# A change to a kernel

A Trainium2 kernel in raw Bass. Each change is traced through the code before it is run; then its result is given, and at the end why.

## The inputs

From the reference program:

~~~python
kernel_name = 'mk_gnn_resnorm_d1_gnn_r8_5acdc9'
~~~

The reference program's inputs, by name, type and shape:

~~~text
x: float32 [12500, 256]
src: int32 [200000]
dst: int32 [200000]
L0_gnn_Wk: float32 [256, 256]
L0_gnn_bk: float32 [256]
L0_gnn_Wq: float32 [256, 256]
L0_gnn_bq: float32 [256]
L0_gnn_Wv: float32 [256, 256]
L0_gnn_bv: float32 [256]
L0_gnn_Wa: float32 [256, 256]
L0_gnn_ba: float32 [256]
L0_gnn_rel_att: float32 [8, 32, 32]
L0_gnn_rel_msg: float32 [8, 32, 32]
L0_gnn_rel_pri: float32 [8]
L0_gnn_skip: float32 []
~~~

## The kernel

This version passes the check below. Parts that the changes do not touch are left out, as marked.

~~~python
from contextlib import ExitStack
import math
import concourse.bass as bass
from concourse import mybir
ALU = mybir.AluOpType
ACT = mybir.ActivationFunctionType
AX = mybir.AxisListType
F32 = mybir.dt.float32
I32 = mybir.dt.int32
P = 128
G = 17
C = P * G
BIG = 1e30
FAR = float(1 << 22)
# ... lines 15 to 21 stand in the diff
    def __init__(self, turn, off):
        self.turn, self.off, self.par = turn, off, off % 2
    def done(self, per=1, credit=0, back=0):
        return self.turn * (2 * per) + ((self.off + 1) * per + credit - back)
    def landed(self, per=16):
        return self.turn * per + (self.off // 2 + 1) * per
    def number(self):
        return self.turn * 2 + self.off
    def next(self):
        return Chunk(self.turn, self.off + 1)
    def prev(self):
        return Chunk(self.turn, self.off - 1)
def gnn_program(nc, x, src, dst, Wk, bk, Wq, bq, Wv, bv, Wa, ba, rel_att, rel_msg, rel_pri, skip, out):
    N, D = x.shape
    E = src.shape[0]
# ... lines 37 to 49 stand in the diff
    NPAIR = -(-N // (2 * P))
    PL = NPAIR // 2
    assert NPAIR == 2 * PL + 1
    with ExitStack() as ctx:
        def sb(name, shape, dt=F32):
            return ctx.enter_context(nc.sbuf_tensor(name, shape, dt))
        def sem(name):
            return ctx.enter_context(nc.semaphore(name))
        kv_dram = nc.dram_tensor("kv_rows", (N, 2 * D), F32, kind="Internal").ap()
        src_pad = nc.dram_tensor("src_pad", (EP,), I32, kind="Internal").ap()
        dst_pad = nc.dram_tensor("dst_pad", (EP,), I32, kind="Internal").ap()
        bank = [ctx.enter_context(nc.psum_tensor(f"bank{i}", [P, 512], F32)) for i in range(8)]
        ps_t = bank[0:2]
        ps_q = bank[2:4]
        ps_agg = bank[4]
# ... lines 65 to 78 stand in the diff
        pcol = sb("pcol", [P, 2])
        wkv = sb("wkv", [P, 2, 2 * D])
        bkv = sb("bkv", [P, 2 * D])
        wq = sb("wq", [P, 2, D])
        bqb = sb("bqb", [P, D])
# ... lines 84 to 86 left out
        iota_n = sb("iota_n", [P, P])
        notlast = sb("notlast", [P, 1])
        notfirst = sb("notfirst", [P, 1])
# ... lines 90 to 103 left out
        nb_t = sb("nb_t", [P, SM])
        base_t = sb("base_t", [P, SM])
        nw_t = sb("nw_t", [P, SM])
# ... lines 107 to 109 left out
        xt = sb("xt", [P, 2, 2, D])
        xT = sb("xT", [P, 2, 512])
        kvs = sb("kvs", [P, 2, 2, 2 * D])
# ... lines 113 to 119 stand in the diff
        onehot = sb("onehot", [P, 2, G, P])
        onehotT = sb("onehotT", [P, 2, G, P])
        assert RC <= G * P
        cmp = onehotT[:, 0].rearrange("p g k -> p (g k)")
# ... lines 124 to 134 stand in the diff
        res = sb("res", [P, 2, D])
        prod = sb("prod", [P, 3, 2, D])
# ... lines 137 to 146 stand in the diff
        dab = sb("dab", [P, 2, H])
        ab = sb("ab", [P, 2, H])
        dexp = sb("dexp", [P, G, H])
        state = sb("state", [P, H, DK + 1])
        part = sb("part", [P, H, DK + 1])
# ... lines 152 to 183 left out
        kv_add = sem("kv_add")
        kv_out = [sem("kv_out0"), sem("kv_out1")]
        idx_in = sem("idx_in")
        xw_in = [sem("xw_in0"), sem("xw_in1")]
        e1_done = sem("e1_done")
        gat = [[sem(f"gat{b}_{q}") for q in range(NQ)] for b in range(2)]
        q_edge = sem("q_edge")
        q_used = sem("q_used")
        oh_ready = sem("oh_ready")
        oh_T = sem("oh_T")
        oh_Tc = sem("oh_Tc")
        mask_T = sem("mask_T")
        win_T = sem("win_T")
# ... lines 197 to 210 stand in the diff
        ab_ready = sem("ab_ready")
        w_ready = sem("w_ready")
        agg_done = sem("agg_done")
        agg_read = sem("agg_read")
# ... lines 215 to 218 left out
        yy_ready = sem("yy_ready")
        ln_step = sem("ln_step")
        rs_ready = sem("rs_ready")
        fin_done = sem("fin_done")
        out_done = sem("out_done")
        dstep = sem("dstep")
# ... lines 225 to 230 stand in the diff
        N_WTS = 16 * (4 + 4 + HPB + 1 + 2 * HPB)
        N_CONST = 12
        def rows2(t, base):
            d = t.shape[1]
            return bass.AP(t.tensor, base, [[2 * d, P], [d, 2], [1, d]])
# ... lines 236 to 239 left out
        def _(sp):
            sp.dma_start(row1[0:1, 0:ROWS], bass.AP(dst.tensor, 0, [[RC, 1], [RC, ROWS]]),
                         allow_slow_non_contiguous=True).then_inc(row_in, 16)
            for k, wm in enumerate((Wk, Wv, Wq, Wa)):
                sp.dma_start(wl[:, k], wm.rearrange("(a p) i -> p a i", p=P)).then_inc(wts_in, 16)
# ... lines 245 to 251 left out
            sp.dma_start(skc[:, 0:1], bass.AP(skip.tensor, 0, [[0, P], [1, 1]])).then_inc(wts_in, 16)
# ... lines 253 to 265 left out
            def load_tile(t, base):
                sp.wait_ge(x_T, t.done())
                sp.dma_start(xt[:, t.par], rows2(x, base)).then_inc(x_in[t.par], 16)
            def store_tile(t, base):
                sp.wait_ge(kv_add, t.done(credit=2))
                sp.dma_start(rows2(kv_dram, base), kvs[:, t.par]).then_inc(kv_out[t.par], 16)
# ... lines 272 to 287 left out
            def load_chunk(c, s):
                first = sp.value_load(base_i[0:1, bass.ds(s, 1)], min_val=0, max_val=EP - C - 2)
                second = sp.snap(first + 1)
                node = sp.value_load(nb_i[0:1, bass.ds(s + 1, 1)], min_val=0, max_val=(N - P) * D)
                sp.wait_ge(e1_done, c.done())
                sp.nop(nofuse=True)
                sp.dma_start(dst_l[:, c.par], bass.AP(dst_pad.tensor, first, [[G, P], [1, G + 2]]))\
# ... lines 295 to 301 stand in the diff
                node = sp.value_load(nb_i[0:1, bass.ds(s, 1)], min_val=0, max_val=(N - P) * D)
                sp.wait_ge(fin_done, c.done(credit=1))
                sp.nop(nofuse=True)
                sp.wait_ge(out_done, c.done(per=16, credit=32))
# ... lines 306 to 315 stand in the diff
            sp.nop(nofuse=True)
        @block.gpsimd
        def _(pool):
            step = [0]
            def link(ins):
                step[0] += 1
                ins.then_inc(pool_step, 1)
                pool.wait_ge(pool_step, step[0])
# ... lines 324 to 358 left out
            pool.indirect_dma_start(out=drow[:, :], out_offset=None,
                                    in_=dst.rearrange("(a b) -> a b", b=RC),
                                    in_offset=bass.IndirectOffsetOnAxis(ap=rowi[:, 0:1], axis=0),
                                    bounds_check=ROWS - 1, oob_is_err=False).then_inc(drow_in, 16)
            for b in range(2):
                pool.memset(kv[:, b], 0.0).then_inc(setup, 1)
            pool.wait_ge(kv_out[0], 16 * (PL + 2))
            pool.wait_ge(kv_out[1], 16 * (PL + 1))
# ... lines 367 to 384 stand in the diff
            pe.wait_ge(consts, N_CONST)
            pe.wait_ge(fold_in, 1)
            for k in range(4):
                for a in range(2):
                    r = rfold[:, k, a] if k < 3 else ident[:, :]
# ... lines 390 to 392 left out
                    last = nc.tensor.matmul(bank[2 * k + 1][:, a * P:(a + 1) * P], bwide[:, k, a], r,
                                            start=True, stop=True)
                last.then_inc(fold_mm, 1)
# ... lines 396 to 409 left out
            def project(t):
                pe.wait_ge(x_in[t.par], t.landed())
                pe.wait_ge(x_Tc, t.done())
                for j in range(2):
                    for kh in range(2):
                        last = nc.tensor.transpose(bank[0][:, (2 * j + kh) * P:(2 * j + kh + 1) * P],
                                                   xt[:, t.par, j, kh * P:(kh + 1) * P], ident[:, :])
                last.then_inc(x_T, 1)
                pe.wait_ge(x_Tc, t.done(credit=1))
                pe.wait_ge(kv_add, t.done())
                for j in range(2):
                    for kh in range(2):
                        last = nc.tensor.matmul(bank[2 + 2 * t.par + j][:, :],
                                                xT[:, t.par, (2 * j + kh) * P:(2 * j + kh + 1) * P],
                                                wkv[:, kh], start=(kh == 0), stop=(kh == 1))
                last.then_inc(kv_mm, 1)
# ... lines 426 to 430 left out
            pe.wait_ge(kv_add, 2 * PL + 3)
            def window_q(c):
                pe.wait_ge(xw_in[c.par], c.landed())
                pe.wait_ge(q_done, c.done(credit=1))
                for kh in range(2):
                    last = nc.tensor.transpose(ps_win[:, kh * P:(kh + 1) * P], xw[:, c.par, kh * P:(kh + 1) * P],
                                               ident[:, :])
                last.then_inc(win_T, 1)
                pe.wait_ge(win_Tc, c.done())
                for kh in range(2):
                    last = nc.tensor.matmul(ps_win[:, D:2 * D], xwT[:, kh * P:(kh + 1) * P], wq[:, kh],
                                            start=(kh == 0), stop=(kh == 1))
                last.then_inc(win_q, 1)
# ... lines 444 to 452 stand in the diff
                last.then_inc(q_edge, 1)
            def transpose_onehots(c, t):
# ... lines 455 to 460 stand in the diff
                                               onehot[:, c.par, g], ident[:, :])
                if t == NT - 1:
                    for m in range(2):
                        last = nc.tensor.transpose(ps_t[(c.par + t) % 2][0:H, (m + 2) * P:(m + 3) * P],
                                                   mlc[:, m], ident[:, :])
                last.then_inc(oh_T, 1)
            def finish_T(c):
                pe.wait_ge(tn_ready, c.done(credit=1))
                for kh in range(2):
                    last = nc.tensor.transpose(ps_fin[:, kh * P:(kh + 1) * P], tn[:, kh * P:(kh + 1) * P],
                                               ident[:, :])
                last.then_inc(tn_T, 1)
            def finish_mm(c):
                pe.wait_ge(tn_Tc, c.done(credit=1))
                for kh in range(2):
# ... lines 476 to 521 stand in the diff
        def _(act):
            act.wait_ge(wts_in, N_WTS)
            nc.scalar.activation(skc[:, 1:2], skc[:, 0:1], ACT.Exp, scale=-1.0).then_inc(skip_exp, 1)
            def copy_xT(t):
                act.wait_ge(x_T, t.done(credit=2))
                act.wait_ge(kv_mm, t.done())
                nc.scalar.activation(xT[:, t.par], bank[0][:, :], ACT.Copy).then_inc(x_Tc, 1)
# ... lines 529 to 532 left out
            def copy_xwT(c):
                act.wait_ge(win_T, c.done())
                nc.scalar.activation(xwT[:, :], ps_win[:, 0:D], ACT.Copy).then_inc(win_Tc, 1)
            def copy_onehotT(c, t):
                g0, gn = TGROUPS[t]
# ... lines 538 to 545 stand in the diff
                act.wait_ge(tn_T, c.done(credit=1))
                nc.scalar.activation(tT[:, :], ps_fin[:, 0:D], ACT.Copy).then_inc(tn_Tc, 1)
            def statistics(c):
                act.wait_ge(yy_ready, c.done(credit=1))
                nc.scalar.activation(scratch[:, :], yy[:, :], ACT.Copy, accum_out=ln[:, 0:1]).then_inc(ln_step, 1)
                act.wait_ge(ln_step, c.done(per=4, credit=1))
                nc.scalar.activation(ln[:, 1:2], ln[:, 0:1], ACT.Copy, scale=-1.0 / D).then_inc(ln_step, 1)
                act.wait_ge(ln_step, c.done(per=4, credit=2))
                nc.scalar.activation(scratch[:, :], yy[:, :], ACT.Square, bias=ln[:, 1:2],
                                     accum_out=ln[:, 2:3]).then_inc(ln_step, 1)
                act.wait_ge(ln_step, c.done(per=4, credit=3))
                nc.scalar.activation(ln[:, 3:4], ln[:, 2:3], ACT.Ln, bias=eps_c[:, :], scale=1.0 / D)\
                    .then_inc(ln_step, 1)
                act.wait_ge(ln_step, c.done(per=4, credit=4))
                nc.scalar.activation(ln[:, 4:5], ln[:, 3:4], ACT.Exp, scale=-0.5).then_inc(rs_ready, 1)
            copy_xwT(Chunk(0, 0))
# ... lines 562 to 581 stand in the diff
        def _(v):
            step = [0]
            def link(ins):
                step[0] += 1
                ins.then_inc(dve_setup, 1)
                v.wait_ge(dve_setup, step[0])
# ... lines 588 to 590 left out
            for k in range(4):
                for a in range(2):
                    link(v.tensor_copy(bwide[:, k, a], bcol[:, k, a:a + 1].to_broadcast([P, P])))
# ... lines 594 to 600 stand in the diff
            link(v.reciprocal(skc[:, 3:4], skc[:, 2:3]))
            link(v.tensor_scalar(skc[:, 4:5], skc[:, 3:4], -1.0, 2.0, ALU.mult, ALU.add))
            for k, (wt, off, bt) in enumerate(((wkv, 0, bkv), (wkv, D, bkv), (wq, 0, bqb), (wa, 0, bab))):
                v.wait_ge(fold_mm, k + 1)
                link(v.tensor_copy(wt[:, :, off:off + D], bank[2 * k][:, :].rearrange("p (a c) -> p a c", a=2)))
                if k < 3:
                    last = v.tensor_copy(bt[:, off:off + D], bank[2 * k + 1][:, 0:D])
                else:
                    last = v.tensor_scalar(bt[:, :], bank[2 * k + 1][:, 0:D], skc[:, 3:4], None, ALU.mult)
                last.then_inc(fold_cp, 1)
# ... lines 611 to 625 left out
            v.scalar_tensor_tensor(out=tcol[:, 2:3], in0=tcol[:, 9:10], scalar=float(RC), in1=tcol[:, 10:11],
                                   op0=ALU.mult, op1=ALU.add).then_inc(tab_in, 1)
# ... lines 628 to 632 left out
            v.tensor_scalar(tcol[:, 4:5], tcol[:, 11:12], 1.0, None, ALU.add).then_inc(tab_in, 1)
# ... lines 634 to 653 left out
            link(v.scalar_tensor_tensor(out=base_t[:, :], in0=iota_s[:, :], scalar=float(C), in1=bank[4][:, 0:SM],
                                        op0=ALU.mult, op1=ALU.add))
            link(v.tensor_copy(base_i[0:1, :], base_t[0:1, :]))
            link(v.memset(nb_i[0:1, 0:1], 0))
            link(v.tensor_scalar(nb_i[0:1, 1:SM + 1], nb_t[0:1, :], float(D), None, ALU.mult))
# ... lines 659 to 666 stand in the diff
            link(v.memset(ab[:, :, :], 0.0))
# ... lines 668 to 675 stand in the diff
                v.wait_ge(kv_mm, t.done(credit=2))
                v.wait_ge(kv_out[t.par], t.landed())
                for j in range(2):
                    last = v.tensor_tensor(kvs[:, t.par, j], bank[2 + 2 * t.par + j][:, :], bkv[:, :], ALU.add)
                last.then_inc(kv_add, 1)
# ... lines 681 to 684 left out
            def lapped(ins):
                count[0] += 1
                ins.then_inc(dstep, 1)
                return count[0]
            def settle(c, k):
                v.wait_ge(dstep, c.done(per=K_DVE, credit=STEPS0 + k, back=K_DVE))
            def dlink(c, ins):
                settle(c, lapped(ins))
# ... lines 693 to 725 stand in the diff
                v.wait_ge(q_edge, c.done(per=NQ, credit=q + 1, back=NQ))
                v.tensor_tensor(prod[:, q % 3, 0:gn], kv[:, c.par, g0:g0 + gn, 0:D],
                                ps_q[(c.par + q) % 2][:, 0:gn * D].rearrange("p (g d) -> p g d", d=D),
                                ALU.mult).then_inc(q_used, 1)
            def scores(c, q):
                g0, gn = PAIRS[q]
                v.wait_ge(q_used, c.done(per=NQ, credit=2 + q + 1, back=NQ))
# ... lines 733 to 743 stand in the diff
                dlink(at, v.scalar_tensor_tensor(out=zz[:, 0], in0=state[:, :, DK], scalar=0.0, in1=state[:, :, DK],
                                                 op0=ALU.is_equal, op1=ALU.add))
# ... lines 746 to 751 stand in the diff
                v.scalar_tensor_tensor(out=yy[:, :], in0=ps_fin[:, D:2 * D], scalar=skc[:, 3:4],
                                       in1=res[:, c.par], op0=ALU.mult, op1=ALU.add).then_inc(yy_ready, 1)
            def normalise(c, at):
                v.wait_ge(rs_ready, c.done(credit=1))
                lapped(v.tensor_scalar(ln[:, 5:6], ln[:, 2:3], 1.0 / D, EPS, ALU.mult, ALU.add))
                dlink(at, v.tensor_tensor(ln[:, 6:7], ln[:, 4:5], ln[:, 4:5], ALU.mult))
                dlink(at, v.scalar_tensor_tensor(out=ln[:, 7:8], in0=ln[:, 6:7], scalar=-0.5, in1=ln[:, 5:6],
                                                 op0=ALU.mult, op1=ALU.mult))
                dlink(at, v.scalar_tensor_tensor(out=ln[:, 8:9], in0=ln[:, 7:8], scalar=1.5, in1=ln[:, 4:5],
                                                 op0=ALU.add, op1=ALU.mult))
                v.tensor_scalar(outb[:, c.par], yy[:, :], ln[:, 1:2], ln[:, 8:9], ALU.add, ALU.mult)\
# ... lines 763 to 832 stand in the diff
NAMES = ["x", "src", "dst", "L0_gnn_Wk", "L0_gnn_bk", "L0_gnn_Wq", "L0_gnn_bq", "L0_gnn_Wv", "L0_gnn_bv",
         "L0_gnn_Wa", "L0_gnn_ba", "L0_gnn_rel_att", "L0_gnn_rel_msg", "L0_gnn_rel_pri", "L0_gnn_skip"]
def kernel(**inputs):
# ... lines 836 to 840 left out
    for name in NAMES:
# ... lines 842 to 844 left out
        args.append(nc.dram_tensor(name, a.shape, mybir.dt.from_np(a.dtype), kind="ExternalInput").ap())
# ... lines 846 to 848 left out
~~~

## The check

Each version is built for the chip and then run in the instruction-level simulator with its race detector on. The run must end, and the outputs must be finite and agree with the reference within bounds. A version can fail by a data race, a semaphore race, a deadlock, NaN or inf, wrong values, a read of memory that it has not written, or a refusal by the build. The simulator fills memory that was never written with NaN and refuses most reads of bytes that still belong to an earlier tile.

## Change 1, to the kernel above

~~~diff
--- before.py
+++ after.py
@@ -15,7 +15,6 @@
 EPS = 1e-5
 PAIRS = [(g, min(2, G - g)) for g in range(0, G, 2)]
 NQ = len(PAIRS)
-WGROUPS = [(0, 4), (4, 4), (8, 4), (12, 5)]
 TGROUPS = [(g, min(4, G - g)) for g in range(0, G, 4)]
 NT = len(TGROUPS)
 class Chunk:
@@ -37,13 +36,14 @@
     H, DK, _ = rel_att.shape
     HPB = P // DK
     assert D == 2 * P and H * DK == D and H == 8
-    NW = len(WGROUPS)
     W = -(-N // P)
     ROWS = 125
     RC = E // ROWS
     assert ROWS * RC == E and W + 1 <= P
     J = E // C + 1
     SM = 2 * ((W + J + 6) // 2)
+    WC = H * (DK + 1)
+    WX = WC + H + 1
     assert SM <= 512
     TAIL = 16 * (-(-(4 * C + 16) // 16))
     EP = 1 + E + TAIL
@@ -65,14 +65,13 @@
         ps_small = bank[5]
         ps_fin = bank[6]
         ps_win = bank[7]
-        MAXE = ps_small[:, 0:G * H]
-        TAILT = ps_small[0:H, 136:264]
-        CARRYT = ps_small[:, 264:392]
-        CARRY = CARRYT[:, 0:H]
-        NMAX = ps_small[:, 400:409]
+        TAILT = ps_small[0:H, 0:P]
+        HEADT = ps_small[0:H, P:2 * P]
+        CARRYT = [ps_small[:, (k + 2) * P:(k + 3) * P] for k in range(2)]
+        NMAX = ps_agg[:, WC:WX]
         ident = sb("ident", [P, P])
-        wv = sb("wv", [P, G, H, DK + 1])
-        wl = bass.AP(wv, 0, [[G * H * (DK + 1), P], [2 * D, 4], [D, 2], [1, D]])
+        wv = sb("wv", [P, G, WX])
+        wl = bass.AP(wv, 0, [[G * WX, P], [2 * D, 4], [D, 2], [1, D]])
         rfold = sb("rfold", [P, 3, 2, P])
         bcol = sb("bcol", [P, 4, 2])
         bwide = sb("bwide", [P, 4, 2, P])
@@ -113,7 +112,8 @@
         dst_l = sb("dst_l", [P, 2, G + 2], I32)
         src_l = sb("src_l", [P, 2, G], I32)
         rel = sb("rel", [P, 2, G + 2])
-        nbc = sb("nbc", [P, 2, 2])
+        nbc = sb("nbc", [P, 1])
+        nwc = sb("nwc", [P, 2])
         off_w = sb("off_w", [P, G])
         gidx = sb("gidx", [P, 2, G], I32)
         kv = sb("kv", [P, 2, G, 2 * D])
@@ -124,11 +124,14 @@
         drow = onehotT[:, 1].rearrange("p g k -> p (g k)").bitcast(I32)[:, 0:RC]
         same = sb("same", [P, G + 1])
         msk = sb("msk", [P, G + 1])
-        afwd = sb("afwd", [P, 2, H, G])
-        headm = sb("headm", [P, 2, G])
+        runs = sb("runs", [P, 2, H * G + 1])
+        headm = sb("headm", [P, 2, 2, G])
+        lastedge = sb("lastedge", [P, 2, G])
         lk = sb("lk", [P, 4])
         mlc = sb("mlc", [P, 2, H])
-        mlT = sb("mlT", [H, 2, 2, P])
+        mlT = sb("mlT", [H, 2, 1, P])
+        linkT = sb("linkT", [H, 2, P + 1])
+        passT = sb("passT", [H, 2, P])
         xw = sb("xw", [P, 2, D])
         xwT = sb("xwT", [P, D])
         qf = sb("qf", [P, 2, D])
@@ -137,10 +140,10 @@
         score = sb("score", [P, H, G])
         fmax = sb("fmax", [P, H, G])
         xs = sb("xs", [H, P + 1])
-        ut = sb("ut", [P, P])
-        tu = sb("tu", [P, H, G])
-        tl = sb("tl", [P, 2, H + 1, G])
-        mc = sb("mc", [P, H])
+        ys = sb("ys", [H, P + 1])
+        ut = sb("ut", [P, 2, P])
+        bmax = sb("bmax", [P, H, G])
+        tu = sb("tu", [P, 2, H, G])
         m4 = sb("m4", [P, 3, H])
         mrun = sb("mrun", [P, H])
         pres = sb("pres", [P, 1])
@@ -197,14 +200,12 @@
         win_Tc = sem("win_Tc")
         win_q = sem("win_q")
         q_done = sem("q_done")
+        res_done = sem("res_done")
+        masks_ready = sem("masks_ready")
         tail_ready = sem("tail_ready")
         tail_T = sem("tail_T")
         ut_ready = sem("ut_ready")
         carry_T = sem("carry_T")
-        tl_ready = sem("tl_ready")
-        nmax_mm = sem("nmax_mm")
-        mc_ready = sem("mc_ready")
-        maxe_mm = sem("maxe_mm")
         d_ready = sem("d_ready")
         ex_ready = sem("ex_ready")
         dab_ready = sem("dab_ready")
@@ -225,6 +226,9 @@
         def bc(ap, axis, n):
             shape = list(ap.shape)
             return ap.unsqueeze(axis).to_broadcast(shape[:axis] + [n] + shape[axis:])
+        def heads(ap):
+            dims = " ".join("abc"[:len(ap.shape) - 1])
+            return ap.rearrange(f"{dims} (h d) -> {dims} h d", h=H)
         def turns(eng):
             eng.wait_ge(tables, 1)
             return eng.value_load(cnt_i[0:1, 0:1], min_val=1, max_val=SM // 2 - 1)
@@ -295,7 +299,7 @@
                     .then_inc(idx_in, 16)
                 sp.dma_start(src_l[:, c.par], bass.AP(src_pad.tensor, second, [[G, P], [1, G]]))\
                     .then_inc(idx_in, 16)
-                sp.wait_ge(q_done, c.done())
+                sp.wait_ge(res_done, c.done())
                 sp.nop(nofuse=True)
                 sp.dma_start(xw[:, c.par], rows1(x, node)).then_inc(xw_in[c.par], 16)
             def store_window(c, s):
@@ -306,10 +310,11 @@
                 sp.nop(nofuse=True)
                 sp.dma_start(rows1(out, node), outb[:, c.par]).then_inc(out_done, 16)
             load_chunk(Chunk(0, 0), 0)
+            load_chunk(Chunk(0, 1), 1)
             with sp.Fori(0, n) as i:
                 for b in range(2):
                     c = Chunk(i, b)
-                    load_chunk(c.next(), 2 * i + b + 1)
+                    load_chunk(c.next().next(), 2 * i + b + 2)
                     store_window(c.prev(), 2 * i + b)
             store_window(Chunk(n, -1), 2 * n)
             sp.wait_ge(out_done, n * 32 + 48)
@@ -367,18 +372,21 @@
             pool.wait_ge(setup, 2)
             n = turns(pool)
             last_row = pool.to_reg(N - 1)
+            def gather(c):
+                pool.wait_ge(e1_done, c.done(credit=1))
+                pool.nop(nofuse=True)
+                for q, (g0, gn) in enumerate(PAIRS):
+                    pool.wait_ge(w_ready, c.done(per=NQ, credit=q + 1, back=NQ))
+                    pool.nop(nofuse=True)
+                    for g in range(g0, g0 + gn):
+                        pool.indirect_dma_start(
+                            out=kv[:, c.par, g, :], out_offset=None, in_=kv_dram,
+                            in_offset=bass.IndirectOffsetOnAxis(ap=gidx[:, c.par, g:g + 1], axis=0),
+                            bounds_check=last_row, oob_is_err=False).then_inc(gat[c.par][q], 16)
+            gather(Chunk(0, 0))
             with pool.Fori(0, n) as i:
                 for b in range(2):
-                    c = Chunk(i, b)
-                    pool.wait_ge(e1_done, c.done(credit=1))
-                    pool.wait_ge(w_ready, c.done(per=NW))
-                    pool.nop(nofuse=True)
-                    for q, (g0, gn) in enumerate(PAIRS):
-                        for g in range(g0, g0 + gn):
-                            pool.indirect_dma_start(
-                                out=kv[:, b, g, :], out_offset=None, in_=kv_dram,
-                                in_offset=bass.IndirectOffsetOnAxis(ap=gidx[:, b, g:g + 1], axis=0),
-                                bounds_check=last_row, oob_is_err=False).then_inc(gat[b][q], 16)
+                    gather(Chunk(i, b).next())
         @block.tensor
         def _(pe):
             pe.wait_ge(wts_in, N_WTS)
@@ -444,9 +452,10 @@
             def spread_q(c, q):
                 if q == 0:
                     pe.wait_ge(q_done, c.done(credit=2))
-                    pe.wait_ge(oh_Tc, c.done(per=NT, credit=2))
                 pe.wait_ge(q_used, c.done(per=NQ, credit=q + 1, back=NQ))
                 g0, gn = PAIRS[q]
+                if g0 % 4 == 0:
+                    pe.wait_ge(oh_Tc, c.done(per=NT, credit=2 + g0 // 4 + 1, back=NT))
                 for g in range(g0, g0 + gn):
                     last = nc.tensor.matmul(ps_q[(c.par + q) % 2][:, (g - g0) * D:(g - g0 + 1) * D],
                                             onehotT[:, c.par, g], qf[:, c.par], start=True, stop=True)
@@ -455,6 +464,8 @@
                 g0, gn = TGROUPS[t]
                 if t == 0:
                     pe.wait_ge(oh_ready, c.done())
+                if t == NT - 1:
+                    pe.wait_ge(masks_ready, c.done())
                 pe.wait_ge(oh_Tc, c.done(per=NT, credit=t + 1, back=NT))
                 for g in range(g0, g0 + gn):
                     last = nc.tensor.transpose(ps_t[(c.par + t) % 2][:, (g - g0) * P:(g - g0 + 1) * P],
@@ -476,46 +487,42 @@
                     last = nc.tensor.matmul(ps_fin[:, D:2 * D], tT[:, kh * P:(kh + 1) * P], wa[:, kh],
                                             start=(kh == 0), stop=(kh == 1))
                 last.then_inc(y_mm, 1)
-            window_q(Chunk(0, 0))
+            def aggregate(c, q):
+                pe.wait_ge(w_ready, c.done(per=NQ, credit=NQ + q + 1))
+                g0, gn = PAIRS[q]
+                for g in range(g0, g0 + gn):
+                    last = nc.tensor.matmul(ps_agg[:, 0:WX], onehot[:, c.par, g], wv[:, g],
+                                            start=(g == 0), stop=(g == G - 1))
+                if q == NQ - 1:
+                    last.then_inc(agg_done, 1)
+            c0 = Chunk(0, 0)
+            window_q(c0)
             for t in range(NT):
-                transpose_onehots(Chunk(0, 0), t)
+                transpose_onehots(c0, t)
+            for q in range(NQ):
+                spread_q(c0, q)
             n = turns(pe)
             with pe.Fori(0, n) as i:
                 for b in range(2):
                     c = Chunk(i, b)
+                    pe.wait_ge(tail_ready, c.done())
+                    nc.tensor.transpose(TAILT, bmax[:, :, G - 1], ident[:, :])
+                    nc.tensor.transpose(HEADT, bmax[:, :, 0], ident[:, :]).then_inc(tail_T, 1)
+                    window_q(c.next())
+                    transpose_onehots(c.next(), 0)
+                    pe.wait_ge(ut_ready, c.done())
+                    nc.tensor.transpose(CARRYT[0], ut[:, 0], ident[:, :])
+                    nc.tensor.transpose(CARRYT[1], ut[:, 1], ident[:, :]).then_inc(carry_T, 1)
+                    transpose_onehots(c.next(), 1)
+                    finish_T(c.prev())
+                    pe.wait_ge(agg_read, c.done())
                     for q in range(NQ):
-                        spread_q(c, q)
-                        if q == 4:
-                            finish_T(c.prev())
-                        if q == 5:
+                        spread_q(c.next(), q)
+                        aggregate(c, q)
+                        if q == 0:
                             finish_mm(c.prev())
-                    window_q(c.next())
-                    pe.wait_ge(tail_ready, c.done())
-                    nc.tensor.transpose(TAILT, fmax[:, :, G - 1], ident[:, :]).then_inc(tail_T, 1)
-                    pe.wait_ge(ut_ready, c.done())
-                    nc.tensor.transpose(CARRYT, ut[:, :], ident[:, :]).then_inc(carry_T, 1)
-                    pe.wait_ge(tl_ready, c.done())
-                    for g in range(G):
-                        last = nc.tensor.matmul(NMAX, onehot[:, b, g], tl[:, b, :, g], start=(g == 0), stop=(g == G - 1))
-                    last.then_inc(nmax_mm, 1)
-                    pe.wait_ge(mc_ready, c.done())
-                    for g in range(G):
-                        last = nc.tensor.matmul(MAXE[:, g * H:(g + 1) * H], onehotT[:, b, g], mc[:, :],
-                                                start=True, stop=True)
-                    last.then_inc(maxe_mm, 1)
-                    transpose_onehots(c.next(), 0)
-                    transpose_onehots(c.next(), 1)
-                    pe.wait_ge(agg_read, c.done())
-                    for k, (g0, gn) in enumerate(WGROUPS):
-                        pe.wait_ge(w_ready, c.done(per=NW, credit=NW + k + 1))
-                        for g in range(g0, g0 + gn):
-                            last = nc.tensor.matmul(ps_agg[:, 0:H * (DK + 1)], onehot[:, b, g],
-                                                    wv[:, g].rearrange("p h d -> p (h d)"),
-                                                    start=(g == 0), stop=(g == G - 1))
-                        if k == len(WGROUPS) - 1:
-                            last.then_inc(agg_done, 1)
-                        if k + 2 < NT:
-                            transpose_onehots(c.next(), k + 2)
+                        if q + 2 < NT:
+                            transpose_onehots(c.next(), q + 2)
             finish_T(Chunk(n, -1))
             finish_mm(Chunk(n, -1))
         @block.scalar
@@ -538,8 +545,8 @@
                 act.wait_ge(oh_T, c.done(per=NT, credit=t + 1, back=NT))
                 src_bank = ps_t[(c.par + t) % 2]
                 if t == NT - 1:
-                    nc.scalar.activation(mlT[:, c.par].rearrange("p m k -> p (m k)"), src_bank[0:H, 2 * P:4 * P],
-                                         ACT.Copy).then_inc(mask_T, 1)
+                    nc.scalar.activation(mlT[:, c.par, 0], src_bank[0:H, 2 * P:3 * P], ACT.Copy)
+                    nc.scalar.activation(linkT[:, c.par, 0:P], src_bank[0:H, 3 * P:4 * P], ACT.Copy).then_inc(mask_T, 1)
                 nc.scalar.activation(onehotT[:, c.par, g0:g0 + gn].rearrange("p g k -> p (g k)"),
                                      src_bank[:, 0:gn * P], ACT.Copy).then_inc(oh_Tc, 1)
             def copy_tT(c):
@@ -562,20 +569,24 @@
             for t in range(NT):
                 copy_onehotT(Chunk(0, 0), t)
             n = turns(act)
+            def merge_factors(c):
+                act.wait_ge(dab_ready, c.done(credit=1))
+                nc.scalar.activation(ab[:, :, :], dab[:, :, :], ACT.Exp).then_inc(ab_ready, 1)
             with act.Fori(0, n) as i:
                 for b in range(2):
                     c = Chunk(i, b)
+                    merge_factors(c.prev())
+                    copy_xwT(c.next())
+                    copy_onehotT(c.next(), 0)
+                    copy_onehotT(c.next(), 1)
                     copy_tT(c.prev())
-                    copy_xwT(c.next())
+                    act.wait_ge(d_ready, c.done())
+                    nc.scalar.activation(heads(wv[:, :, 0:WC])[:, :, :, DK], dexp[:, :, :], ACT.Exp)\
+                        .then_inc(ex_ready, 1)
+                    for t in range(2, NT):
+                        copy_onehotT(c.next(), t)
                     statistics(c.prev())
-                    act.wait_ge(dab_ready, c.done())
-                    act.wait_ge(agg_read, c.done())
-                    nc.scalar.activation(ab[:, :, :], dab[:, :, :], ACT.Exp).then_inc(ab_ready, 1)
-                    act.wait_ge(d_ready, c.done())
-                    act.wait_ge(agg_done, c.done())
-                    nc.scalar.activation(wv[:, :, :, DK], dexp[:, :, :], ACT.Exp).then_inc(ex_ready, 1)
-                    for t in range(NT):
-                        copy_onehotT(c.next(), t)
+            merge_factors(Chunk(n, -1))
             copy_tT(Chunk(n, -1))
             statistics(Chunk(n, -1))
         @block.vector
@@ -594,7 +605,7 @@
             for a in range(2):
                 link(v.tensor_scalar(rfold[:, 2, a], ident[:, :], pcol[:, a:a + 1], 1.0 / math.sqrt(DK),
                                      ALU.mult, ALU.mult))
-            link(v.memset(tl[:, :, :, :], 0.0))
+            link(v.memset(ys[:, :], -BIG))
             v.memset(xs[:, :], -BIG).then_inc(fold_in, 1)
             v.wait_ge(skip_exp, 1)
             link(v.tensor_scalar(skc[:, 2:3], skc[:, 1:2], 1.0, None, ALU.add))
@@ -659,8 +670,10 @@
             link(v.memset(nw_t[:, :], -BIG))
             link(v.tensor_tensor(nw_t[:, 1:SM], nb_t[:, 1:SM], nb_t[:, 0:SM - 1], ALU.is_equal))
             link(v.tensor_scalar(nw_t[:, 1:SM], nw_t[:, 1:SM], BIG, -BIG, ALU.mult, ALU.add))
-            link(v.memset(afwd[:, :, :, 0:1], -BIG))
-            link(v.memset(ut[:, :], 0.0))
+            link(v.memset(runs[:, :, :], -BIG))
+            link(v.memset(linkT[:, :, :], -BIG))
+            link(v.memset(ut[:, :, :], 0.0))
+            link(v.memset(nwc[:, :], 0.0))
             link(v.memset(eps_c[:, :], EPS))
             link(v.memset(mrun[:, :], -BIG))
             link(v.memset(state[:, :, :], 0.0))
@@ -668,8 +681,8 @@
             link(v.memset(res[:, :, :], 0.0))
             link(v.memset(ps_agg[:, :], 0.0))
             for k, (s, by) in enumerate(((x_T, 2), (x_Tc, 1), (kv_mm, 2), (kv_out[0], 16), (kv_out[1], 16),
-                          (kv_add, 2), (e1_done, 1), (q_done, 2), (out_done, 32), (w_ready, 2 * NW), (q_used, 2),
-                          (oh_Tc, 2), (agg_done, 1), (ab_ready, 1))):
+                          (kv_add, 2), (e1_done, 1), (q_done, 2), (res_done, 2), (out_done, 32), (w_ready, 2 * NQ), (q_used, 2),
+                          (oh_Tc, 2), (agg_done, 1))):
                 v.memset(cell[:, k:k + 1], 0.0).then_inc(s, by)
             v.memset(cell[:, 15:16], 0.0).then_inc(tables, 1)
             def add_bias(t):
@@ -693,33 +706,36 @@
             def edges_in(c, at):
                 p = c.par
                 v.wait_ge(idx_in, c.done(per=32))
-                lapped(v.tensor_copy(nbc[:, p, 0:1], nb_t[:, bass.ds(c.number(), 1)]))
-                dlink(at, v.tensor_copy(nbc[:, p, 1:2], nw_t[:, bass.ds(c.number(), 1)]))
-                dlink(at, v.tensor_scalar(rel[:, p], dst_l[:, p], nbc[:, p, 0:1], None, ALU.subtract))
+                dlink(at, v.tensor_copy(nbc[:, :], nb_t[:, bass.ds(c.number(), 1)]))
+                dlink(at, v.tensor_scalar(rel[:, p], dst_l[:, p], nbc[:, :], None, ALU.subtract))
                 dlink(at, v.tensor_scalar(off_w[:, :], rel[:, p, 1:G + 1], float(P), FAR, ALU.is_ge, ALU.mult))
                 v.tensor_tensor(gidx[:, p], off_w[:, :], src_l[:, p], ALU.add).then_inc(e1_done, 1)
-            def one_hots(c, at):
-                lapped(v.tensor_tensor(onehot[:, c.par], bc(iota_n[:, :], 1, G), bc(rel[:, c.par, 1:G + 1], 2, P),
-                                       ALU.is_equal))
+            def one_hots(c):
+                v.tensor_tensor(onehot[:, c.par], bc(iota_n[:, :], 1, G), bc(rel[:, c.par, 1:G + 1], 2, P),
+                                ALU.is_equal).then_inc(oh_ready, 1)
             def masks(c, at):
                 p = c.par
+                lapped(v.tensor_copy(nwc[:, p:p + 1], nw_t[:, bass.ds(c.number(), 1)]))
+                lapped(v.tensor_scalar(headm[:, p, 0], rel[:, p, 1:G + 1], rel[:, p, 1:2], BIG, ALU.is_equal, ALU.mult))
+                lapped(v.tensor_scalar(headm[:, p, 1], rel[:, p, 1:G + 1], rel[:, p, G:G + 1], BIG,
+                                       ALU.is_equal, ALU.mult))
                 dlink(at, v.tensor_tensor(same[:, :], rel[:, p, 1:G + 2], rel[:, p, 0:G + 1], ALU.is_equal))
+                lapped(v.tensor_scalar(headm[:, p], headm[:, p], -BIG, None, ALU.add))
                 dlink(at, v.tensor_tensor(same[:, G:G + 1], same[:, G:G + 1], notlast[:, :], ALU.mult))
                 dlink(at, v.tensor_scalar(msk[:, :], same[:, :], BIG, -BIG, ALU.mult, ALU.add))
-                lapped(v.tensor_scalar(tl[:, p, H, :], same[:, 1:G + 1], -1.0, 1.0, ALU.mult, ALU.add))
-                lapped(v.tensor_copy(afwd[:, p, :, 1:G], bc(msk[:, 1:G], 1, H)))
-                lapped(v.tensor_tensor(lk[:, 0:1], msk[:, 0:1], notfirst[:, :], ALU.min))
-                dlink(at, v.tensor_reduce(lk[:, 1:2], msk[:, 1:G], AX.X, ALU.min))
-                dlink(at, v.tensor_tensor(lk[:, 2:3], lk[:, 0:1], lk[:, 1:2], ALU.add))
-                lapped(v.tensor_copy(mlc[:, 1], lk[:, 0:1].to_broadcast([P, H])))
-                lapped(v.tensor_copy(mlc[:, 0], lk[:, 2:3].to_broadcast([P, H])))
-                dlink(at, v.tensor_scalar(headm[:, p], rel[:, p, 1:G + 1], rel[:, p, 1:2], BIG, ALU.is_equal, ALU.mult))
-                v.tensor_scalar(headm[:, p], headm[:, p], -BIG, None, ALU.add).then_inc(oh_ready, 1)
-            def window_in(c):
+                lapped(v.tensor_scalar(lastedge[:, p], same[:, 1:G + 1], -1.0, 1.0, ALU.mult, ALU.add))
+                lapped(v.tensor_copy(runs[:, p, 0:H * G].rearrange("p (h g) -> p h g", h=H)[:, :, 1:G],
+                                     bc(msk[:, 1:G], 1, H)))
+                lapped(v.tensor_reduce(mlc[:, 0], bc(msk[:, 1:G], 1, H), AX.X, ALU.min))
+                v.tensor_tensor(mlc[:, 1], msk[:, 0:1].to_broadcast([P, H]), notfirst[:, :].to_broadcast([P, H]),
+                                ALU.min).then_inc(masks_ready, 1)
+            def window_q_in(c):
                 v.wait_ge(win_q, c.done())
-                v.tensor_tensor(qf[:, c.par], ps_win[:, D:2 * D], bqb[:, :], ALU.add)
+                v.tensor_tensor(qf[:, c.par], ps_win[:, D:2 * D], bqb[:, :], ALU.add).then_inc(q_done, 1)
+            def residual(c):
+                v.wait_ge(xw_in[c.par], c.landed())
                 v.scalar_tensor_tensor(out=res[:, c.par], in0=xw[:, c.par], scalar=skc[:, 4:5], in1=bab[:, :],
-                                       op0=ALU.mult, op1=ALU.add).then_inc(q_done, 1)
+                                       op0=ALU.mult, op1=ALU.add).then_inc(res_done, 1)
             def multiply(c, q):
                 g0, gn = PAIRS[q]
                 v.wait_ge(gat[c.par][q], c.landed(per=16 * gn))
@@ -733,11 +749,17 @@
                 return lapped(v.tensor_reduce(score[:, :, g0:g0 + gn].rearrange("p h g -> p g h"),
                                               prod[:, q % 3, 0:gn].rearrange("p g (h d) -> p g h d", d=DK),
                                               AX.X, ALU.add))
+            def merge_maxima(c, at):
+                v.wait_ge(agg_done, c.done(credit=1))
+                dlink(at, v.tensor_scalar(pres[:, :], NMAX[:, H:H + 1], BIG, -BIG, ALU.mult, ALU.add))
+                lapped(v.tensor_scalar(m4[:, 1], mrun[:, :], nwc[:, c.par:c.par + 1], None, ALU.add))
+                dlink(at, v.tensor_scalar(m4[:, 0], NMAX[:, 0:H], pres[:, :], None, ALU.add))
+                dlink(at, v.tensor_tensor(mrun[:, :], m4[:, 0], m4[:, 1], ALU.max))
+                v.tensor_tensor(dab[:, 0], m4[:, 1], mrun[:, :], ALU.subtract)
+                v.tensor_tensor(dab[:, 1], m4[:, 0], mrun[:, :], ALU.subtract).then_inc(dab_ready, 1)
             def merge(c, at):
-                v.wait_ge(agg_done, c.done(credit=1))
                 v.wait_ge(ab_ready, c.done(credit=1))
-                v.tensor_tensor(part[:, :, :], ps_agg[:, 0:H * (DK + 1)].rearrange("p (h d) -> p h d", h=H),
-                                bc(ab[:, 1], 2, DK + 1), ALU.mult)
+                v.tensor_tensor(part[:, :, :], heads(ps_agg[:, 0:WC]), bc(ab[:, 1], 2, DK + 1), ALU.mult)
                 v.tensor_tensor(state[:, :, :], state[:, :, :], bc(ab[:, 0], 2, DK + 1), ALU.mult).then_inc(agg_read, 1)
                 v.wait_ge(agg_read, c.done(credit=1))
                 dlink(at, v.tensor_tensor(state[:, :, :], state[:, :, :], part[:, :, :], ALU.add))
@@ -746,6 +768,14 @@
                 dlink(at, v.reciprocal(zz[:, 1], zz[:, 0]))
                 v.tensor_tensor(tn[:, :].rearrange("p (h d) -> p h d", h=H), state[:, :, 0:DK],
                                 bc(zz[:, 1], 2, DK), ALU.mult).then_inc(tn_ready, 1)
+            def weigh(c, q):
+                g0, gn = PAIRS[q]
+                if q == 0:
+                    v.wait_ge(ex_ready, c.done())
+                w4 = heads(wv[:, g0:g0 + gn, 0:WC])
+                v.tensor_tensor(w4[:, :, :, 0:DK],
+                                kv[:, c.par, g0:g0 + gn, D:2 * D].rearrange("p g (h d) -> p g h d", d=DK),
+                                bc(w4[:, :, :, DK], 3, DK), ALU.mult).then_inc(w_ready, 1)
             def finish(c, at):
                 v.wait_ge(y_mm, c.done(credit=1))
                 v.wait_ge(out_done, c.done(per=16, credit=16))
@@ -763,70 +793,86 @@
                     .then_inc(fin_done, 1)
             def flat(t):
                 return t.rearrange("p h g -> p (h g)")
+            def back(t, width, first, n, rows=None):
+                return bass.AP(t, first, [[width, rows or t.shape[0]], [-1, n]])
+            def maxima(c, at):
+                b = c.par
+                dlink(at, v.tensor_tensor_scan(flat(fmax[:, :, :]), runs[:, b, 0:H * G], flat(score[:, :, :]), -BIG,
+                                               ALU.add, ALU.max))
+                v.tensor_tensor_scan(back(bmax, H * G, H * G - 1, H * G),
+                                     back(runs, 2 * (H * G + 1), b * (H * G + 1) + H * G, H * G),
+                                     back(fmax, H * G, H * G - 1, H * G), -BIG, ALU.add, ALU.max)\
+                    .then_inc(tail_ready, 1)
+                v.wait_ge(mask_T, c.done())
+                lapped(v.tensor_tensor(passT[:, 0], mlT[:, b, 0], linkT[:, b, 0:P], ALU.add))
+                dlink(at, v.tensor_tensor(passT[:, 1], mlT[:, b, 0], linkT[:, b, 1:P + 1], ALU.add))
+                merge_maxima(c.prev(), at)
+                one_hots(c.next())
+                v.wait_ge(tail_T, c.done())
+                lapped(v.tensor_tensor_scan(xs[:, 1:P + 1], passT[:, 0], TAILT, -BIG, ALU.add, ALU.max))
+                dlink(at, v.tensor_tensor_scan(back(ys, P + 1, P - 1, P), back(passT, 2 * P, 2 * P - 1, P),
+                                               back(ps_small, 512, 2 * P - 1, P, H), -BIG, ALU.add, ALU.max))
+                v.tensor_tensor(ut[0:H, 0], xs[:, 0:P], linkT[:, b, 0:P], ALU.add)
+                v.tensor_tensor(ut[0:H, 1], ys[:, 1:P + 1], linkT[:, b, 1:P + 1], ALU.add).then_inc(ut_ready, 1)
+                merge(c.prev(), at)
+                masks(c.next(), at)
+                v.wait_ge(carry_T, c.done())
+                v.wait_ge(tail_ready, c.done())
+                for k in range(2):
+                    last = lapped(v.tensor_tensor(tu[:, k], bc(CARRYT[k][:, 0:H], 2, G), bc(headm[:, b, k], 1, H),
+                                                  ALU.add))
+                settle(at, last)
+                dlink(at, v.tensor_tensor(tu[:, 0], tu[:, 0], tu[:, 1], ALU.max))
+                dlink(at, v.tensor_tensor(tu[:, 0], tu[:, 0], bmax[:, :, :], ALU.max))
+                v.tensor_tensor(dexp[:, :, :], score[:, :, :].rearrange("p h g -> p g h"),
+                                tu[:, 0].rearrange("p h g -> p g h"), ALU.subtract).then_inc(d_ready, 1)
+                v.tensor_tensor(wv[:, :, WC:WC + H], tu[:, 0].rearrange("p h g -> p g h"), bc(lastedge[:, b], 2, H),
+                                ALU.mult)
+                v.tensor_copy(wv[:, :, WX - 1], lastedge[:, b])
+                edges_in(c.next().next(), at)
+                window_q_in(c.next())
             count = [0]
             K_DVE, STEPS0 = 0, 0
             c0 = Chunk(0, 0)
             edges_in(c0, c0)
-            one_hots(c0, c0)
+            edges_in(c0.next(), c0)
+            one_hots(c0)
             masks(c0, c0)
-            window_in(c0)
-            K_DVE, STEPS0 = 38, count[0]
+            window_q_in(c0)
+            residual(c0)
+            def score_groups(c, at, between):
+                reduced = []
+                for q in range(NQ):
+                    between(q)
+                    if q >= 3:
+                        settle(at, reduced[q - 3])
+                    multiply(c, q)
+                    if q >= 1:
+                        reduced.append(scores(c, q - 1))
+                settle(at, scores(c, NQ - 1))
+            score_groups(c0, c0, lambda q: None)
+            K_DVE, STEPS0 = 42, count[0]
             n = turns(v)
             with v.Fori(0, n) as i:
                 for b in range(2):
                     c = Chunk(i, b)
                     count[0] = 0
-                    edges_in(c.next(), c)
-                    multiply(c, 0)
-                    reduced = []
-                    for q in range(1, NQ):
-                        if q >= 3:
-                            settle(c, reduced[q - 3])
-                        multiply(c, q)
-                        reduced.append(scores(c, q - 1))
+                    maxima(c, c)
+                    def between(q):
+                        weigh(c, q)
                         if q == 2:
-                            merge(c.prev(), c)
-                        if q == 5:
                             finish(c.prev(), c)
-                        if q == 7:
+                        if q == 4:
+                            v.wait_ge(yy_ready, c.done())
+                            residual(c.next())
+                        if q == 6:
                             normalise(c.prev(), c)
-                    settle(c, scores(c, NQ - 1))
-                    v.tensor_tensor_scan(flat(fmax[:, :, :]), flat(afwd[:, b]), flat(score[:, :, :]), -BIG,
-                                         ALU.add, ALU.max).then_inc(tail_ready, 1)
-                    one_hots(c.next(), c)
-                    v.wait_ge(tail_T, c.done())
-                    v.wait_ge(mask_T, c.done())
-                    dlink(c, v.tensor_tensor_scan(xs[:, 1:P + 1], mlT[:, b, 0], TAILT, -BIG, ALU.add, ALU.max))
-                    v.tensor_tensor(ut[0:H, :], xs[:, 0:P], mlT[:, b, 1], ALU.add).then_inc(ut_ready, 1)
-                    masks(c.next(), c)
-                    v.wait_ge(carry_T, c.done())
-                    v.wait_ge(tail_ready, c.done())
-                    dlink(c, v.tensor_tensor(tu[:, :, :], bc(CARRY, 2, G), bc(headm[:, b], 1, H), ALU.add))
-                    dlink(c, v.tensor_tensor(tu[:, :, :], tu[:, :, :], fmax[:, :, :], ALU.max))
-                    v.tensor_tensor(tl[:, b, 0:H], tu[:, :, :], bc(tl[:, b, H], 1, H), ALU.mult)\
-                        .then_inc(tl_ready, 1)
-                    window_in(c.next())
-                    v.wait_ge(nmax_mm, c.done())
-                    v.tensor_scalar(pres[:, :], NMAX[:, H:H + 1], BIG, -BIG, ALU.mult, ALU.add)
-                    v.tensor_copy(mc[:, :], NMAX[:, 0:H]).then_inc(mc_ready, 1)
-                    v.wait_ge(mc_ready, c.done())
-                    lapped(v.tensor_scalar(m4[:, 0], mc[:, :], pres[:, :], None, ALU.add))
-                    dlink(c, v.tensor_scalar(m4[:, 1], mrun[:, :], nbc[:, b, 1:2], None, ALU.add))
-                    dlink(c, v.tensor_tensor(mrun[:, :], m4[:, 0], m4[:, 1], ALU.max))
-                    v.tensor_tensor(dab[:, 0], m4[:, 1], mrun[:, :], ALU.subtract)
-                    v.tensor_tensor(dab[:, 1], m4[:, 0], mrun[:, :], ALU.subtract).then_inc(dab_ready, 1)
-                    v.wait_ge(maxe_mm, c.done())
-                    v.tensor_tensor(dexp[:, :, :], score[:, :, :].rearrange("p h g -> p g h"),
-                                    MAXE.rearrange("p (g h) -> p g h", h=H), ALU.subtract).then_inc(d_ready, 1)
-                    v.wait_ge(ex_ready, c.done())
-                    for g0, gn in WGROUPS:
-                        v.tensor_tensor(wv[:, g0:g0 + gn, :, 0:DK],
-                                        kv[:, b, g0:g0 + gn, D:2 * D].rearrange("p g (h d) -> p g h d", d=DK),
-                                        bc(wv[:, g0:g0 + gn, :, DK], 3, DK), ALU.mult).then_inc(w_ready, 1)
+                    score_groups(c.next(), c, between)
                     assert count[0] == K_DVE, count
             end = Chunk(n, -1)
             at = Chunk(n, 0)
             count[0] = 0
+            merge_maxima(end, at)
             merge(end, at)
             finish(end, at)
             normalise(end, at)
~~~

### Trace

1. Hunks in order.
- WGROUPS and NW go; WC = 8·33 = 264 and WX = 273 arrive.
- NMAX moves to `ps_agg[:, 264:273]`. Bank 5 now holds TAILT, HEADT and two CARRYT blocks.
- `wv` widens to [P, G, 273]. `runs`, `bmax`, `ys`, `linkT`, `passT`, `lastedge` and `nwc` are new; `ut`, `tu` and `headm` double; `tl`, `afwd` and `mc` go.
- Semaphores `res_done` and `masks_ready` are added; four go.
- SP prefetches two chunks ahead. Pool gathers one chunk ahead, pair by pair.
- PE interleaves `spread_q(c.next())` with `aggregate(c)`.
- ACT is reordered, and `merge_factors` moves to the previous chunk.
- DVE gets backward scans, `merge_maxima` and `weigh`, with K_DVE = 42.

2. Does the loop lap 42 times? In `maxima`: fmax 1, passT 2, `merge_maxima` 4, xs and ys 2, `merge` 3, `masks` 10, tu 2, the two max ops 2, `edges_in` 3, giving 29. Nine `scores` make 38, and `normalise` adds 4, giving 42. The assert holds. In the prologue K_DVE is 0, so `settle` waits for plain k. In the tail at=(n,0) it waits for 84n+STEPS0+k. Both agree.

3. Backward scan indices. `runs` rows are 2·137 = 274 wide. `back(runs, 274, b*137+136, 136)` visits 136 down to 1, so output j uses runs[j+1]. At j = h·17+16 that is either a column-0 entry of the next head or entry 136. Both keep -BIG from `memset(runs)`, since `masks` writes only 1:G. So bmax[j] = max(bmax[j+1]+link, fmax[j]), the run maximum within the partition. For ys, `back(passT, 256, 255, 128)` walks passT[:,1] and `back(ps_small, 512, 255, P, H)` walks HEADT at columns 255..128, from row 0. The indices are right. The VectorE page names step ±1 for its fast mode, so reversed steps are legal, and each scan has only one PSUM input.

4. Meaning across partitions. xs[p+1] = max(xs[p]+ml[p]+link[p], tail[p]); ys[p] = max(ys[p+1]+ml[p]+link[p+1], head[p]). `linkT[:, :, P]` and `ys[:, P]` are read; both come from memsets of -BIG, and ACT writes only 0:P. `ut[0]` adds link[p] and `ut[1]` adds link[p+1], matching headm 0 (equals first edge) and 1 (equals last edge). A run spanning several partitions gets its full maximum. Values stay finite.

5. First trip, NaN question. `merge_maxima((0,-1))` waits for agg_done 1, the initial credit. NMAX is 0 from the ps_agg memset and nwc[1] is 0, so m4 is -1e30 twice, dab is 0 and ab is 1. State is 0 and the `is_equal` guard makes the divisor 1. Nothing unwritten is read. The ab_ready credit is removed, but ACT's `merge_factors((0,-1))` supplies 1 on dab_ready 1, and `merge` waits for 1. The end waits for 2n+1, and ACT makes 2n+1.

6. Same-engine reads on DVE. `pres` is settled before m4[0], and the m4[0] settle covers m4[1]. passT[:,0] is covered by the passT[:,1] dlink, xs by the ys dlink, and the two tu writes by `settle(at, last)`. In `masks`, the raw headm pair is covered by the `same` dlink before the in-place add. The bmax read in the second max follows the tail_ready wait. Each closes on its own line.

7. Does `res_done` let the DMA overwrite xw while PE transposes it? Chunk 2's load waits for 3, being 2 credits plus residual(0). `window_q_in` waits for win_q, which PE posts after the transposes, and precedes `residual` on DVE both in the prologue and in the loop. So res_done also carries the PE read. The res[next.par] write is guarded by `v.wait_ge(yy_ready, c.done())`.

8. kv reuse. Gather of chunk k pair q waits for w_ready 9k+q+1. With 18 credits that is `weigh(k-2, q)`, the last reader. Chunk 0 needs at most 9. PE's `aggregate(c,q)` needs 9k+18+q+1, exactly `weigh(c,q)`. gidx[c.par] is rewritten by `edges_in(c+2)` in trip c, after `multiply(c,8)` waited for every gather in trip c-1.

9. wv reuse. ACT no longer waits for agg_done, yet writes column DK. Its d_ready(c) follows DVE's wait for agg_done of c-1 in `merge_maxima`, so the earlier PE reads are over. DVE's writes at 264:273 run beside ACT's at 32, 65, …, 263, which are different bytes. They precede `weigh`'s increments on the in-order DVE, so PE sees them.

10. PSUM banks. Bank 4: PE writes after agg_read, DVE reads after agg_done. Bank 5: TAILT and HEADT are read before ut_ready, and PE writes CARRYT after it; the next TAILT waits for tail_ready, after tu is formed. Bank 6: DVE's read in `finish` precedes the next tn_ready, and `finish_mm` follows tn_Tc. Bank 7: q_done and win_Tc separate the users. ps_q alternates because nine pairs are odd; q_used 9k+q+1 carries 2 credits. The ps_t banks alternate likewise over five groups. No two engines meet.

11. One-hots and masks. `one_hots(c.next())` overwrites the buffer aggregate(c-1) read, after the agg_done wait. mlc is rewritten after mask_T(c). ACT's mlT copy precedes linkT's, which carries mask_T. onehotT copies follow oh_T, which PE issues after the old spreads.

12. Deadlock trace, trip (0,0). DVE scans, and tail_ready releases the two transposes. DVE posts dab_ready and oh_ready=2; ACT forms ab and copies xwT. PE runs window_q(1) and transpose 0. DVE forms ut, PE transposes it and runs transpose 1. `merge` posts agg_read and tn_ready, finish_T proceeds, ACT copies tT, then takes d_ready and posts ex_ready. window_q_in(1) gives q_done 4, so spread 0 starts. weigh 0 and multiply 0 follow, with aggregate 0, finish_mm and transpose 2. Transpose 4 comes after aggregate 2, which needs weigh 2, which precedes `finish`; statistics then finishes before normalise at q=6. spread at g0=8 needs copy t=2, issued at q=0. No cycle.

13. SP. Load(0,1) waits for e1_done 2, supplied by edges_in(c0); load(0,2) waits for 3, also from the prologue. There are 2+2n loads and 2+2n edges_in calls. idx_in therefore has one chunk in flight. Highest indices are base_i[2n+1] and nb_i[2n+2]; n ≤ SM/2-1 keeps these at SM-1 and SM. The base values past the last chunk rest on left-out lines. If each later base steps by C, TAIL of about 4C covers one further chunk. The final xw load has no reader.

14. Space grows by about 695 floats per partition, roughly 2.8 KiB; no sum is needed. `cell` uses columns 0..13 and 15.

15. No fault was found. The riskiest new access is the xw overwrite now gated by `res_done`; it closes on `v.wait_ge(win_q, c.done())` in `window_q_in`, ahead of `residual`. The remaining doubt is the unseen table values for the extra prefetched chunk. The forecast is that the version will pass.

Verdict before the run: it passes the check (chance of passing: 80 in 100).

### Result

The version passed the check.

## Why change 1 passed

A near version failed with a data race:

~~~text
RaceCondition: Single-core race (core 0)
WRITE(res) without proper synchronization with prior op READ(res) which is DVE instruction #275, but this WRITE is only synchronized with DVE instructions through #270.
[cut]
~~~

From that version to this one:

~~~diff
--- before.py
+++ after.py
@@ -863,4 +863,6 @@
                         if q == 2:
                             finish(c.prev(), c)
+                        if q == 4:
+                            v.wait_ge(yy_ready, c.done())
                             residual(c.next())
                         if q == 6:
~~~

The tightest spot is the single engine reuse of `res`. In trip c, `finish(c.prev(), c)` reads `res[:, c.par]` of chunk c-1 and `residual(c.next())` writes that of chunk c+1. With two buffers these are the same half, and both instructions are DVE's.

The near version ran `residual(c.next())` directly after `finish` at q == 2. `residual` waits for `xw_in` alone, which says nothing about `finish`, so the checker reported WRITE(res) against READ(res) by DVE #275, ordered only through #270. #275 is likely the `yy` instruction in `finish`, since the message gives no source line.

This version moves the write to q == 4 behind `v.wait_ge(yy_ready, c.done())`. `yy_ready` has no credit and the `yy` instruction increments it once per trip. For chunk number k the wait asks for k+1, which is `finish` of chunk k-1, the instruction that reads the half.

The deciding rule comes from the message: DVE program order alone does not order this write after the read. The VectorE page measures the missing protection for read-after-write.

On a chip. No chip run of this version is shown, and a pass in the simulator leaves that open.

The trace in hindsight. The forecast was right. Step 7 decided it: it names the `res[next.par]` write and closes it on the `yy_ready` wait, in one line and without counting k+1. Step 15 ranked the `xw` overwrite as riskiest; the near run shows `res` was the place.

Three small slips, none of which changes the verdict. Step 3 says "each scan has only one PSUM input": the `fmax` and `bmax` scans have none; the `xs` and `ys` scans have one each. Step 8 says `multiply(c,8)` waited for every gather: it waits for `gat[c.par][8]` alone, and the nine `multiply` calls together wait for them all. Step 14 gives 2.8 KiB: 695 floats are 2,780 bytes, about 2.7 KiB.

The recounts hold: 29+9+4 = 42 laps, 695 added floats, 14 credited cells. Step 13 rested on left-out table lines for the extra prefetched chunk; the pass settles that doubt for the tested inputs.

To carry over. When a change moves a write into a two-deep buffer to another place on the same engine, find the last read of that half and the semaphore wait covering it; under this checker, DVE program order alone did not order the write after the read.
